# A change to a kernel

A Trainium2 kernel in raw Bass. Each change is traced through the code before it is run; then its result is given, and at the end why.

## The inputs

The reference program's inputs, by name, type and shape:

~~~text
x: float32 [12500, 256]
src: int32 [200000]
dst: int32 [200000]
edge_weight: float32 [200000]
L0_gnn_W: float32 [2, 4, 256, 32]
L0_gnn_b: float32 [2, 4, 32]
L0_gnn_att: float32 [1, 4, 64]
L0_gnn_scale: float32 [2, 4, 32]
L0_gnn_offset: float32 [2, 4, 32]
L1_gnn_W_msg: float32 [512, 256]
L1_gnn_b_msg: float32 [256]
L1_gnn_W_upd: float32 [512, 256]
L1_gnn_b_upd: float32 [256]
L1_gnn_gamma: float32 [256]
L1_gnn_beta: float32 [256]
~~~

## The kernel

This version passes the check below. Parts that the changes do not touch are left out, as marked.

~~~python
import concourse.bass as bass
from concourse import mybir
from contextlib import ExitStack
f32 = mybir.dt.float32
i32 = mybir.dt.int32
bf16 = mybir.dt.bfloat16
ALU = mybir.AluOpType
ACT = mybir.ActivationFunctionType
AX = mybir.AxisListType
N = 12500
E = 200000
NT = 98
NP = 49
LASTR = N - 97 * 128
NROW = NT * 128
CH = 1563
CROWS = 1664
NS = 1664
NGT = NS // 4
NG = 407
NC = 13
NB = 100
LANES = 125
COLS = 16
CAP = 48
PW = 5 * CAP + 2
LROWS = 19
LC = LROWS * 128
ZROW = NT * LROWS
C_ID, C_IO, C_LT, C_PID, C_STEP, C_DUMP, C_BIG = 0, 128, 256, 384, 385, 398, 399
CW = 400
# ... lines 32 to 42 stand in the diff
T_ENDS = 5
T_STEP = T_ENDS + 4
T_CHUNK = T_STEP + 2
T_TILE = T_CHUNK + 1
T_FLAG = T_TILE + 7 + 5
T_FIRST = T_FLAG + 4
T_DONE = T_FIRST + 12 + 1
U_KEYS = {"u0": 4, "u1": 3}
U_EDGE = {"u0": 12, "u1": 12}
U_ROOT = 2 + 16
U_NORM = 7 + U_ROOT
U_X1 = 11 + U_ROOT + U_NORM
U_MID = U_X1 + 2
U_FIN = 5 + 2 * U_NORM
FIRSTS = [(2, c0, min(c0 + 4, NC)) for c0 in range(0, NC, 4)]
TABS = [(kind, c0, min(c0 + 4, NC)) for kind in range(2) for c0 in range(0, NC, 4)]
PARTS = [(c0, min(c0 + 4, NC)) for c0 in range(0, NC, 4)]
TABE = [(kind, c0, c1) for c0, c1 in PARTS for kind in range(2)]
SHARED = {"b_" + n: ("s_" + m, NB) for n, m in (("hs", "oh"), ("me", "pr"), ("mm", "rk"), ("rc", "L"), ("rv", "F"), ("s2", "O"), ("sc", "lb"),
                                                ("sq", "rec"), ("var", "e2"), ("xc", "eq"), ("z", "or"), ("y", "pay"))}
SHARED.update({"d_xt" + g: ("a_xt" + g, 16 * (13 if g == "0" else 12)) for g in "012"})
SHARED.update({"f_" + n: ("d_" + m, NP) for n, m in (("oh", "ar"), ("m", "hs"), ("acc", "me"), ("ag", "xc"), ("qe", "rv"),
                                                     ("ot", "s2"), ("re", "sc"), ("sq", "z"))})
SHARED.update({"g_" + n: ("d_" + m, NP) for n, m in (("re", "re"), ("at", "lk"), ("tr", "u"), ("mm", "mm"), ("sq", "sq"), ("add", "x"),
                                                     ("r1", "rc"), ("v1", "var"), ("h", "as"))})
SHARED.update({"g_gm": ("a_gm", NP)})
SHARED.update({"g_" + n: ("b_" + n, NP) for n in ("rn", "sr", "r2", "v2")})
SHARED.update({"g_" + n: ("b_" + m, 2 * NP) for n, m in (("n1", "nm"), ("b1", "bn"), ("a1", "ag"))})
SHARED.update({f"f_g{g + 4}": (f"e_g{g}", 64 * ((NG - g + 3) // 4)) for g in range(4)})
SHARED.update({"ump": ("u0p", 2 * 1600), "u1p": ("e_d", NG), "ufp": ("tp", 3 + len(TABE)), "umv": ("tb", T_DONE), "u_w": ("u_l", 96)})
def wait(e, sem, v):
    if isinstance(v, int):
        if v > 0:
            e.wait_ge(sem, v)
    else:
        e.wait_ge(sem, v)
def drive(e, total, u, body, head=1, tail=0):
    for j in range(total):
        body(j, j % u, j // u)
def looped(e, total, body, tail=0):
    body(0, 0, 0)
    with e.Fori(1, total - tail) as i:
        body(i, 0, i)
    for j in range(total - tail, total):
        body(j, 0, j)
def owned(g):
    for j in (g // 8 - 1, g // 8):
        if 0 <= j < NP and g - 8 * j < 12:
            yield j, g - 8 * j
LAST_ROW = [33 * (p + 1) + 11 for p in range(NP)]
# ... lines 93 to 101 left out
        start, per = hurry.get(p, (steps, 1))
        for o in range(steps):
            g = first[p] + (o if o < start else start + (o - start) // per)
            at.setdefault(g, []).append((p, o))
    return at
AT_B = placed(FIRST_B, B_STEPS, {NP - 5: (14, 2), NP - 4: (8, 2), NP - 3: (0, 2), NP - 2: (0, 3)})
AT_F = placed(FIRST_F, F_STEPS, {NP - 4: (8, 2), NP - 3: (0, 2), NP - 2: (0, 3)})
def dense(g, at):
    return at.get(g, ())
def sorting(e, body):
    for j in range(NB + 3):
        body(j, j % 4, j // 4, j < NP)
def uses(i, g, d, u):
    return i + ((g - d) // u + 1)
def gate(e, s):
    e.sem_inc(s, 1)
def uses2(i, g, d):
    return i * 2 + ((g - d) // 2 + 1)
def known(j, *conditions):
    return isinstance(j, int) and any(f(j) for f in conditions)
def gnn(nc, x, xT, src, dst, srcB, dstB, ewB, dst0, W0, b0, att, scale, offset, Wm, bm, Wu, bu, gam, bet, cst, out):
    ctx = ExitStack()
    with ctx:
        def sb(name, shape, dt=f32):
            return ctx.enter_context(nc.sbuf_tensor(name, shape, dt))
        sems = {}
        def S(name):
            name = SHARED[name][0] if name in SHARED else name
            if name not in sems:
                sems[name] = ctx.enter_context(nc.semaphore("q_" + name))
            return sems[name]
        def base(name):
            return SHARED[name][1] if name in SHARED else 0
        def waitn(e, name, v):
            if not isinstance(v, int) or v > 0:
                e.wait_ge(S(name), v + base(name))
        def dram(name, shape, dt=f32):
            return nc.dram_tensor(name, shape, dt).ap()
        srcT = dram("d_src", (CROWS, 128), i32)
        dstT = dram("d_dst", (CROWS, 128), i32)
        d_tile = dram("d_tile", (NC, 128), i32)
        d_t = dram("d_t", (NROW, 256))
        d_l = dram("d_l", ((ZROW + 1) * 256,))
        rows_l = d_l.rearrange("(a b) -> a b", b=256)
        runs_l = d_l.rearrange("(a b c) -> a b c", b=CAP, c=2)
        acc0 = dram("d_acc0", (NROW + 128, 256))
        acc1 = dram("d_acc1", (NROW + 128, 256))
        d_xp = dram("d_xp", (NROW, 256))
        d_x1 = dram("d_x1", (NROW, 256))
        d_p = dram("d_p", (NROW, 256))
# ... lines 152 to 157 stand in the diff
        tabD = sb("tabD", [128, NGT, 4], i32)
        tabN = sb("tabN", [128, NGT, 4])
        tabS = sb("tabS", [128, NGT, 4], i32)
        tabK = sb("tabK", [128, NGT, 4])
        has = sb("has", [128, NT])
        c = sb("cstb", [128, CW])
        ats = sb("ats", [128, NT, 4])
        trow = sb("trow", [NC, 128], i32)
        trowE = sb("trowE", [NC, 128], i32)
        zer = sb("zer", [128, 256])
        flg = sb("flg", [128, 1], i32)
        ident = c[:, C_ID:C_ID + 128]
        iota = c[:, C_IO:C_IO + 128]
        ltri = c[:, C_LT:C_LT + 128]
        ones = sb("ones", [128, 128])
        onesb = sb("onesb", [3, 128], bf16)
        b3 = sb("b3", [3, 3, 256], bf16)
        w0 = sb("w0", [128, 2, 256])
        attb = sb("attb", [128, 256])
        scb = sb("scb", [128, 256])
        ofb = sb("ofb", [128, 256])
        A = sb("arena", [128, AW])
        small = sb("small", [128, 4, 112])
        wm = sb("wm", [128, 2, 512])
        wut = sb("wut", [128, 2, 256])
        bbt = sb("bbt", [128, 256])
        def carve(buf, start=0):
            at = [start]
            def take(*shape):
                n = 1
                for s in shape:
                    n *= s
                v = buf[:, at[0]:at[0] + n]
                at[0] += n
                assert at[0] <= buf.shape[1], at[0]
                if len(shape) == 1:
                    return v
                names = "abcd"[:len(shape)]
                return v.rearrange(f"p ({' '.join(names)}) -> p {' '.join(names)}",
                                   **{k: s for k, s in zip(names, shape)})
            return take
        PS = [ctx.enter_context(nc.psum_tensor(f"ps{i}", [128, 512], f32)) for i in range(8)]
        s_const, s_w, s_pad, s_tab, s_dl = (S(n) for n in ("const", "w", "pad", "tab", "dl"))
        s_A = S("A")
        s_Ap, s_At, s_tl = (S(n) for n in ("Ap", "At", "tl"))
        s_gate = {q.engine: S(f"gate{n}") for n, q in enumerate((nc.gpsimd, nc.vector, nc.scalar, nc.sync))}
        def go(e):
            gate(e, s_gate[e.engine])
        def q4(ap):
            return ap.rearrange("p (a b) -> p a b", a=4)
        def q2(ap):
            return ap.rearrange("p (a b) -> p a b", a=2)
        def b16(v):
            return v.bitcast(bf16)
# ... lines 212 to 222 stand in the diff
        tileA = take(1600).bitcast(i32)
        dst_i = take(1600).bitcast(i32)
        gS = take(NC, 128)
        gD = take(NC, 128)
        g13, h13 = (v[:, 0:NC * NT].rearrange("p (a b) -> p a b", a=NC) for v in (junk, junk2))
        flat = big[:, :, :].rearrange("p a b -> p (a b)")
        take = carve(flat, 8000 + 3456 + 2 * NC * 128)
        tfp = grid(b16(take(1600)), 2)
        payp = b16(take(8000)).rearrange("p (c a t) -> p c a t", a=5, t=2)
        iotaB = b16(take(64))
        msk = grid(b16(take(120)), COLS - 1)
        idb = b16(take(64))
        ngb = b16(take(64))
        ltb = b16(take(64))
        take = carve(flat)
        OHS = [b16(take((NT * COLS + 32) // 2)) for _ in range(4)]
        LB = [b16(take(NT // 2)) for _ in range(2)]
        PR = [grid(b16(take(NT * COLS // 2)), NT) for _ in range(2)]
        EQ = [grid(b16(take(120)), COLS - 1) for _ in range(2)]
        RK = grid(b16(take(COLS)), 2)
        OHR = grid(b16(take(CAP * COLS // 2)), CAP)
        PAY = [grid(b16(take(COLS * PW // 2)), PW) for _ in range(2)]
        REC = [take(2 * CAP) for _ in range(4)]
        take(9856 - 9762)
        take(1600)
        vt = take(1600)
        def ohs(v):
            return v[:, 0:NT * COLS].rearrange("p (c n) -> p c n", n=NT)
        def twos(v):
            return v.rearrange("p c (n t) -> p c n t", t=2)
        take = carve(A)
        padi = take(128).bitcast(i32)
        cnt = take(100)
        before = take(100)
        diag = take(100)
        thr, first, rows, part, lower, flag, wide = (take(1) for _ in range(7))
        ri = take(1).bitcast(i32)
        st, fi, la, nf, bA, bB, dC = (take(100) for _ in range(7))
        st_i, fi_i, la_i, le_i = (take(100).bitcast(i32) for _ in range(4))
        tS, cS, tfl = (take(NC) for _ in range(3))
        cI, tI = (take(NC).bitcast(i32) for _ in range(2))
        dbi = take(100).bitcast(i32)
        dbase = take(100)
        lim, tl, cm, ncnt, nrow, ovA, ovE, ovF, over = (take(1) for _ in range(9))
        offi = [take(1).bitcast(i32) for _ in range(4)]
        nci = take(1).bitcast(i32)
        nri = take(1).bitcast(i32)
        dg, nsr, fsl = (take(100) for _ in range(3))
        tSe, cSe, tfe = (take(NC) for _ in range(3))
# ... lines 272 to 277 left out
        take = carve(A, top)
# ... lines 279 to 284 left out
        take = carve(A, 7680)
        gR = take(NC, 256)
        take = carve(A, 7680)
        edge = take(NC, 128)
        past = b16(take(NC * 64))
        take = carve(A, 11008)
# ... lines 291 to 293 left out
        take = carve(A)
# ... lines 295 to 312 left out
        take = carve(A)
# ... lines 314 to 316 left out
        take = carve(tabE[:, :, :, :].rearrange("p a b c -> p (a b c)"))
# ... lines 318 to 329 left out
        take = carve(big[:, :, :].rearrange("p a b -> p (a b)"))
# ... lines 331 to 333 left out
        ukf, uct, ufl, udk, uwc = (take(1) for _ in range(5))
        uki, uk2, uix = (take(1).bitcast(i32) for _ in range(3))
        uG, uQ, uM, uO = (take(256) for _ in range(4))
        uE, uL = take(128), take(128)
        vA, vX, vN, vT, vC, vS, vH = (take(256) for _ in range(7))
        vY, vV = take(128), take(128)
        vPQ = take(512)
        v1, v2, v3, v4, v5 = (take(4) for _ in range(5))
        v6 = take(4).bitcast(i32)
        def pair(t, j):
            return t[bass.ds(j * 256, 256), :].rearrange("(b p) c -> p b c", p=128)
        def sm(g, a, n):
            return small[:, g % 4, a:a + n]
        def sb2(p, a, n):
            return small[:, 2 + p % 2, a:a + n]
        def bc2(ap):
            return ap.unsqueeze(1).to_broadcast([128, 2, ap.shape[1]])
        hb = [128, 2, 4, 32]
        b4 = [128, 4, 128]
        def h4(ap):
            return ap.rearrange("p b (h d) -> p b h d", h=4)
        def bh(ap):
            return ap.rearrange("p (b h) -> p b h", b=2)
        def four(rows, j):
            return rows[j // 32:j // 32 + 1, j % 32 * 4:j % 32 * 4 + 4]
        def done(j, last, lag=0):
            return isinstance(j, int) and not 0 <= j - lag < last
        block = ctx.enter_context(nc.Block())
        def stored_own(e):
            for g in range(2):
                e.wait_ge(S(f"d_st{g}"), 16 * (25 - g))
        def stored_p(e):
            e.wait_ge(S("b_s3"), 16 * NP)
        def stored_b(e):
            stored_own(e)
            stored_p(e)
            e.wait_ge(S("b_s1"), 16 * NP)
            e.wait_ge(S("b_s4"), 16 * NP)
        def finished(e):
            for g in range(3):
                e.wait_ge(S(f"g_st{g}"), 16 * (18 if g == 0 else 16))
        def unsorted(e, name, body):
            r = e.alloc_register(name)
            e.load([r], flg[0:1, 0:1])
            with e.If_ne(r, 0):
                body()
        @block.sync
        def _(e):
            e.dma_start(c[:, :], cst).then_inc(s_const, 16)
            e.dma_start(dst_i[0:125, :], dst.rearrange("(p c) -> p c", p=125)).then_inc(s_dl, 16)
# ... lines 384 to 390 stand in the diff
                e.dma_start(t[1562:1563, 0:64], s[1562 * 128:E].rearrange("(a b) -> a b", a=1)).then_inc(s_tab, 16)
            e.wait_ge(s_pad, 3)
            for t, q in ((dstT, padi), (srcT, zer[:, 0:128].bitcast(i32))):
                e.dma_start(t[1562:1563, 64:128], q[0:1, 0:64]).then_inc(s_tab, 16)
                e.dma_start(t[1563:1664, :], q[0:101, :]).then_inc(s_tab, 16)
            e.dma_start(dsB[0:LANES, :], dstB).then_inc(S("s_ind"), 16)
            e.dma_start(dbi, dst0.rearrange("(a b) -> a b", a=1).to_broadcast([128, 100])).then_inc(S("s_ind"), 16)
            for k in range(2):
                for o in range(2):
                    e.dma_start(w0[:, k, o * 128:(o + 1) * 128].rearrange("p (h d) -> p h d", h=4),
                                W0[o, :, k * 128:(k + 1) * 128, :].rearrange("h p d -> p h d")).then_inc(s_w, 16)
            for o in range(2):
                e.dma_start(attb[:, o * 128:(o + 1) * 128].rearrange("p (h d) -> p h d", h=4),
                            att[0:1, :, o * 32:(o + 1) * 32].to_broadcast([128, 4, 32])).then_inc(s_w, 16)
            e.dma_start(scb[:, :], scale.rearrange("(a o) h d -> a (o h d)", a=1).to_broadcast([128, 256])).then_inc(s_w, 16)
            e.dma_start(ofb[:, :], offset.rearrange("(a o) h d -> a (o h d)", a=1).to_broadcast([128, 256])).then_inc(s_w, 16)
            def loadt(p, buf, j, g):
                waitn(e, p + "_mm", j - 3)
                if known(j, lambda j: j == NP - 1):
                    e.dma_start(buf[g % 4][:, :, 0:128 + LASTR],
                                xT.rearrange("(k p) n -> p k n", p=128)[:, :, j * 256:N]).then_inc(S(f"{p}_xt{g % 4}"), 16)
# ... lines 412 to 422 stand in the diff
            e.dma_start(trow[:, :], d_tile).then_inc(s_tl, 16)
            e.dma_start(wm[:, :, 0:256], Wm[0:256, :].rearrange("(k p) n -> p k n", p=128)).then_inc(s_w, 16)
            e.dma_start(wm[:, :, 256:512], Wm[256:512, :].rearrange("(k p) n -> p k n", p=128)).then_inc(s_w, 16)
            e.dma_start(wut[:, :, :], Wu[0:256, :].rearrange("(k p) n -> p k n", p=128)).then_inc(S("w2"), 16)
            e.dma_start(bbt[:, :], bet.rearrange("(a n) -> a n", a=1).to_broadcast([128, 256])).then_inc(S("w2"), 16)
            e.dma_start(nxt_i[0:124, :], dst[1600:E].rearrange("(p c) -> p c", c=1600)[:, 0:1],
                        allow_slow_non_contiguous=True).then_inc(s_dl, 16)
            e.dma_start(nxt_i[124:125, :], dst[E - 1:E].rearrange("(a c) -> a c", a=1)).then_inc(s_dl, 16)
            def load(j, g, i):
                if j == 8:
                    e.wait_ge(s_A, A_LOC)
                    e.dma_start(d_loc.rearrange("(c p) n -> p c n", p=128), gD).then_inc(S("lc"), 16)
                if j + 2 < NP:
                    loadt("a", XT0, j + 2, g + 2)
                q = j - 3
                if q >= 0:
                    waitn(e, "a_gm", q + 1)
                    e.dma_start(pair(d_t, q), TS[q % 4]).then_inc(S(f"a_ts{q % 4}"), 16)
            drive(e, NP + 3, 4, load, tail=5)
            e.wait_ge(S("tb"), T_TILE)
            e.wait_ge(s_tl, 32)
            e.dma_start(d_tile.rearrange("c p -> p c"), tIe, allow_slow_non_contiguous=True).then_inc(s_tl, 16)
            e.wait_ge(s_tl, 48)
            e.dma_start(trowE[:, :], d_tile).then_inc(s_tl, 16)
            e.wait_ge(S("tb"), T_DONE)
            def columns(j):
                waitn(e, "d_mm", j - 2)
                n = 256 if j < NP - 1 else 128 + LASTR
                e.dma_start(XT0B[j % 3][:, :, 0:n], xT.rearrange("(k p) n -> p k n", p=128)[:, :, j * 256:j * 256 + n])\
                 .then_inc(S(f"d_xt{j % 3}"), 16)
            columns(0)
            columns(1)
            for g in range(E_END):
                for j, o in owned(g):
                    if o == 0 and j + 2 < NP:
                        columns(j + 2)
                    if o == 5:
                        waitn(e, f"d_st{j % 2}", 16 * (j // 2))
                        if j < NP - 1:
                            e.dma_start(X0[j % 2], pair(x, j)).then_inc(S(f"d_in{j % 2}"), 16)
                        else:
                            e.dma_start(X0[j % 2][:, 0, :], x[j * 256:j * 256 + 128, :]).then_inc(S(f"d_in{j % 2}"), 16)
                            e.dma_start(X0[j % 2][0:LASTR, 1, :], x[j * 256 + 128:N, :]).then_inc(S(f"d_in{j % 2}"), 16)
                    if o == 11:
                        waitn(e, "d_x", j + 1)
                        e.dma_start(pair(d_xp, j), X0[j % 2]).then_inc(S(f"d_st{j % 2}"), 16)
                for p, o in dense(g, AT_B):
                    if o == 0:
                        waitn(e, f"d_st{p % 2}", 16 * (p // 2 + 1))
                        waitn(e, "b_s1", 16 * (p - 1))
# ... lines 473 to 512 left out
        def _(e):
# ... lines 514 to 516 left out
            e.wait_ge(s_A, A_ROW)
# ... lines 518 to 520 left out
            e.wait_ge(s_A, A_CHUNK)
# ... lines 522 to 767 left out
                if o == 1:
                    waitn(e, "g_mm", p)
                    waitn(e, "g_tr", p + 1)
                    for b in range(2):
                        a = e.activation(AT[:, 2 * b:2 * b + 2, :], q4(PG[:, :])[:, 2 * b:2 * b + 2, :], ACT.Copy,
                                         scale=has[:, 2 * p + b:2 * p + b + 1])
                    a.then_inc(S("g_at"), 1)
                if o == 4:
                    waitn(e, "g_h", p + 1)
                    e.activation(u, u, ACT.Relu).then_inc(S("g_re"), 1)
                if o == 7:
                    waitn(e, "g_v1", p + 1)
                    e.activation(sm(p, 100, 2), sm(p, 98, 2), ACT.Sqrt).then_inc(S("g_sq"), 1)
                if o == 9:
                    waitn(e, "g_a1", 2 * (p + 1))
                    waitn(e, "g_rn", p + 1)
                    for b in range(2):
                        e.activation(u[:, b, :], u[:, b, :], ACT.Identity,
                                     bias=sm(p, 104 + b, 1), scale=sm(p, 102 + b, 1)).then_inc(S("g_n1"), 1)
                if o == 14:
                    waitn(e, "g_v2", p + 1)
                    e.activation(sm(p, 50, 2), sm(p, 48, 2), ACT.Sqrt).then_inc(S("g_sr"), 1)
                if o == 16:
                    waitn(e, "g_rm", p + 1)
                    for b in range(2):
                        e.activation(u[:, b, :], u[:, b, :], ACT.Identity,
                                     bias=sm(p, 54 + b, 1), scale=sm(p, 52 + b, 1)).then_inc(S("g_n2"), 1)
            for g in range(F_END):
                if g + 1 < NG:
                    onehot(g + 1)
                for p, o in dense(g, AT_F):
                    node1(p, o)
                if g < NG:
                    waitn(e, "f_m", 2 * (g + 1))
                    e.activation(G1[g % 8], G1[g % 8], ACT.Relu).then_inc(S("f_re"), 1)
        @block.tensor
        def _(e):
            e.wait_ge(s_pad, 3)
            e.wait_ge(s_A, A_M)
            e.matmul(PS[6][0:NT + 1, 0:1], before[0:125, 0:NT + 1], ones[0:125, 0:1], start=True, stop=True).then_inc(s_Ap, 1)
            e.wait_ge(s_const, 16)
            e.wait_ge(s_A, A_CNT)
            e.matmul(PS[7][:, 0:NT + 1], ones[0:NT + 1, :], diag[0:NT + 1, 0:NT + 1], start=True, stop=True).then_inc(s_Ap, 1)
            def block(n):
                kind, c0, c1 = (TABS + FIRSTS)[n]
                e.wait_ge(s_A, A_LOC + 1)
                waitn(e, "a_re", NP)
                wait(e, s_At, n - 1)
                for cc in range(c0, c1):
                    v = (gD, gS)[kind][:, cc, :] if kind < 2 else nf[:, cc:cc + 1].to_broadcast([128, 128])
# ... lines 818 to 824 stand in the diff
                for k in range(2):
                    e.matmul(o, t[:, k, b * 128:(b + 1) * 128], w0[:, k, c0:c0 + 128], start=(k == 0), stop=False)
                return e.matmul(o, onesb[0:3, :], b3[0:3, 0, c0:c0 + 128], start=False, stop=True)
            e.wait_ge(S("s_prep"), S_PREP)
            def sort(j, g, i, a):
                h = g % 2
                if not done(j, NB):
                    waitn(e, "s_lb", j - 1)
                    t = tfp[0:LANES, j * COLS:j * COLS + COLS, 0]
                    b15 = [LANES, COLS, COLS - 1]
                    o = grid(PS[h][:, 256:496], COLS - 1)
                    e.matmul(o, idb[0:LANES, :], t[:, 0:COLS - 1].unsqueeze(1).to_broadcast(b15), start=True, stop=False)
                    e.matmul(o, ngb[0:LANES, :], t.unsqueeze(2).to_broadcast(b15), start=False, stop=False)
                    e.matmul(o, idb[0:LANES, :], msk[0:LANES], start=False, stop=True)
                    waitn(e, "s_oh", j + 1)
                    for k in range(COLS):
                        m = e.matmul(PS[h][:, 0:NT], ltb[0:LANES, :], OHS[g][0:LANES, k * NT:(k + 1) * NT],
                                     start=(k == 0), stop=(k == COLS - 1))
                    m.then_inc(S("s_L"), 1)
                if not done(j, NB, 1):
                    q = 1 - h
                    waitn(e, "s_rk", j - 2)
                    waitn(e, "s_eq", j)
                    waitn(e, "s_pr", j)
                    o = grid(PS[2 + q][:, 0:7 * COLS], 7)
                    e.matmul(o, idb[0:LANES, :], EQ[q][0:LANES, :, 0:7], start=True, stop=False)
                    e.matmul(o, idb[0:LANES, :], EQ[q][0:LANES, :, 7:14], start=False, stop=False)
                    e.matmul(o[:, :, 0:1], idb[0:LANES, :], EQ[q][0:LANES, :, 14:15], start=False, stop=False)
                    for k in range(NT // 7):
                        m = e.matmul(o, idb[0:LANES, :], PR[q][0:LANES, :, 7 * k:7 * k + 7], start=False, stop=(k == NT // 7 - 1))
                    m.then_inc(S("s_F"), 1)
                if a:
                    waitn(e, "a_re", j - 1)
                    waitn(e, f"a_xt{g}", 16 * uses(i, g, 0, 4))
                    for b in range(2):
                        m = half(PS[6 + h][:, b * 128:(b + 1) * 128], XT0[g], b, 128, 0)
                    m.then_inc(S("a_mm"), 1)
                if not done(j, NB, 2):
                    waitn(e, "s_rec", j - 3)
                    waitn(e, "s_pay", j - 1)
                    for k in range(COLS):
                        for f, n, o in ((0, 2 + 2 * CAP, 0), (2 + 2 * CAP, 2 * CAP, 2), (2 + 4 * CAP, CAP, 2 + CAP)):
                            m = e.matmul(PS[4 + h][:, o:o + n], OHS[(g - 2) % 4][0:LANES, k * NT:k * NT + 128],
                                         PAY[h][0:LANES, k, f:f + n], start=(k == f == 0), stop=(k == COLS - 1 and n == CAP))
                    m.then_inc(S("s_O"), 1)
                if 0 <= j - 52 < len(TABS + FIRSTS):
                    block(j - 52)
            sorting(e, sort)
            e.wait_ge(s_At, len(TABS + FIRSTS))
            e.wait_ge(s_w, 16 * 10)
# ... lines 875 to 1006 left out
                def final(j, g, i):
                    waitn(e, "u_m", 32 * (NT + 1 + j))
                    for k in range(2):
                        e.transpose(PS[4][:, k * 128:(k + 1) * 128], vX[:, k * 128:(k + 1) * 128], ident)
                    for k in range(2):
                        m = e.transpose(PS[4][:, (2 + k) * 128:(3 + k) * 128], vA[:, k * 128:(k + 1) * 128], ident)
                    m.then_inc(S("ufp"), 1)
                    waitn(e, "ufv", j * U_FIN + 1)
                    for k in range(4):
                        e.matmul(PS[5][:, 0:256], vPQ[:, k * 128:(k + 1) * 128], WU[:, k, :], start=(k == 0), stop=False)
                    bias(PS[5][:, 0:256], 2).then_inc(S("ufp"), 1)
                looped(e, NT, final)
            unsorted(e, "pe_u", slow)
        @block.vector
        def _(e):
            n = [0]
            def A1(ins):
                n[0] += 1
                ins.then_inc(s_A, 1)
                e.wait_ge(s_A, n[0])
            m = [0]
            def P1(ins):
                m[0] += 1
                ins.then_inc(S("s_prep"), 1)
                e.wait_ge(S("s_prep"), m[0])
            L = slice(0, LANES)
            e.wait_ge(s_const, 16)
            A1(e.tensor_scalar(thr, c[:, C_PID:C_PID + 1], 128.0, None, ALU.mult))
            P1(e.tensor_copy(ltb, ltri))
            P1(e.tensor_copy(idb, ident))
            P1(e.tensor_scalar(ngb, ident, -1.0, None, ALU.mult))
            P1(e.tensor_copy(iotaB, iota))
            b15 = [128, COLS, COLS - 1]
            P1(e.tensor_tensor(msk, iota[:, 0:COLS - 1].unsqueeze(1).to_broadcast(b15),
                               iota[:, 0:COLS].unsqueeze(2).to_broadcast(b15), ALU.is_ge))
            P1(e.tensor_scalar(msk, msk, 1000.0, None, ALU.mult))
            P1(e.tensor_scalar(tl, c[:, C_PID:C_PID + 1], float(LC), None, ALU.mult))
            P1(e.tensor_copy(ends[:, 0:1], tl))
            P1(e.tensor_scalar(lim, tl, float(LC - CAP), None, ALU.add))
            e.wait_ge(s_dl, 16)
            A1(e.tensor_copy(first[0:125, :], dst_i[0:125, 0:1]))
            A1(e.tensor_scalar(before[0:125, :], c[0:125, C_IO:C_IO + 100], 128.0, first[0:125, :], ALU.mult, ALU.is_gt))
            assert n[0] == A_M
            e.wait_ge(s_Ap, 1)
            A1(e.tensor_scalar(rows[0:NT + 1, :], PS[6][0:NT + 1, 0:1], -1.0, 0.0, ALU.add, ALU.max))
            A1(e.tensor_copy(ri[0:NT + 1, :], rows[0:NT + 1, :]))
            assert n[0] == A_ROW
            e.wait_ge(S("s_in"), 16)
            P1(e.tensor_scalar(tileA[L], srB[L], 7, None, ALU.arith_shift_right))
# ... lines 1056 to 1071 stand in the diff
                               accum_out=part[0:NT + 1, :]))
            A1(e.scalar_tensor_tensor(lower[0:NT + 1, :], rows[0:NT + 1, :], 1600.0, part[0:NT + 1, :], ALU.mult, ALU.add))
            A1(e.tensor_scalar(diag[0:NT + 1, :], c[0:NT + 1, C_ID:C_ID + 100], lower[0:NT + 1, :], None, ALU.mult))
            assert n[0] == A_CNT
            e.wait_ge(s_Ap, 2)
            A1(e.tensor_copy(st[:, 0:NT + 1], PS[7][:, 0:NT + 1]))
            A1(e.tensor_copy(st_i[:, 0:NT + 1], st[:, 0:NT + 1]))
            assert n[0] == A_FLAG
            A1(e.tensor_tensor(dC[:, 0:NT], st[:, 1:NT + 1], st[:, 0:NT], ALU.subtract))
            A1(e.tensor_scalar(has[:, :], dC[:, 0:NT], 0.0, None, ALU.is_gt))
            A1(e.tensor_scalar(bB[:, 0:NT], dC[:, 0:NT], 127.0, None, ALU.add))
            A1(e.tensor_copy(la_i[:, 0:NT], bB[:, 0:NT]))
            A1(e.tensor_scalar(le_i[:, 0:NT], la_i[:, 0:NT], 7, None, ALU.arith_shift_right))
            A1(e.tensor_copy(la[:, 0:NT], le_i[:, 0:NT]))
            A1(e.memset(bA, 0.0))
            A1(e.tensor_copy(bA[:, 1:NT], la[:, 0:NT - 1]))
            a, b = bA, bB
            for k in range(7):
                d = 1 << k
                A1(e.tensor_copy(b[:, 0:d], a[:, 0:d]))
                A1(e.tensor_tensor(b[:, d:NT], a[:, d:NT], a[:, 0:NT - d], ALU.add))
                a, b = b, a
            A1(e.scalar_tensor_tensor(fi[:, 0:NT], a[:, 0:NT], -128.0, st[:, 0:NT], ALU.mult, ALU.add))
            A1(e.tensor_tensor(dC[:, 1:NT], fi[:, 1:NT], fi[:, 0:NT - 1], ALU.subtract))
            b13 = [128, NC, NT - 1]
            A1(e.tensor_tensor(g13[:, :, 0:NT - 1], a[:, 1:NT].unsqueeze(1).to_broadcast(b13),
                               c[:, C_STEP:C_STEP + NC].unsqueeze(2).to_broadcast(b13), ALU.is_le))
            A1(e.tensor_tensor(h13[:, :, 0:NT - 1], g13[:, :, 0:NT - 1], dC[:, 1:NT].unsqueeze(1).to_broadcast(b13), ALU.mult))
            A1(e.tensor_reduce(tS, g13[:, :, 0:NT - 1], AX.X, ALU.add))
            A1(e.tensor_reduce(cS, h13[:, :, 0:NT - 1], AX.X, ALU.add))
            A1(e.tensor_copy(tI, tS))
            A1(e.scalar_tensor_tensor(tfl, c[:, C_STEP:C_STEP + NC], 128.0, cS, ALU.mult, ALU.add))
            A1(e.tensor_scalar(cS, tfl, float(E), None, ALU.min))
            A1(e.tensor_scalar(cS, cS, 0.0, None, ALU.max))
            A1(e.tensor_copy(cI, cS))
            assert n[0] == A_CHUNK
            b98 = [128, NC, NT]
            A1(e.tensor_tensor(g13, a[:, 0:NT].unsqueeze(1).to_broadcast(b98),
                               c[:, C_STEP:C_STEP + NC].unsqueeze(2).to_broadcast(b98), ALU.is_equal))
            A1(e.tensor_reduce(nf[:, 0:NC], g13, AX.X, ALU.max))
            A1(e.tensor_scalar(nf[:, 0:NC], nf[:, 0:NC], -1.0, 1.0, ALU.mult, ALU.add))
            A1(e.tensor_scalar(fsl[:, 0:NT], c[:, C_IO:C_IO + NT], -16.5, -27.5, ALU.mult, ALU.add))
            A1(e.tensor_tensor(fsl[:, 0:NT], fsl[:, 0:NT], a[:, 0:NT], ALU.add))
            A1(e.tensor_tensor(fsl[:, 0:NT], fsl[:, 0:NT], la[:, 0:NT], ALU.add))
            A1(e.tensor_reduce(ovF, fsl[:, 0:NT], AX.X, ALU.max))
            A1(e.tensor_scalar(ovF, ovF, 0.0, None, ALU.is_gt))
            A1(e.tensor_scalar(tfl, tS, 128.0, None, ALU.mult))
            e.wait_ge(S("s_pc"), 1)
            P1(e.tensor_tensor(wB[L], wB[L], payp[L, :, 1, 0], ALU.subtract))
            assert m[0] == P_W1
            e.wait_ge(S("s_ind"), 32)
            P1(e.tensor_copy(dbase, dbi))
            b100 = [LANES, NB, COLS]
# ... lines 1125 to 1136 stand in the diff
            P1(e.tensor_tensor(edge, iota.unsqueeze(1).to_broadcast([128, NC, 128]), tSe.unsqueeze(2).to_broadcast([128, NC, 128]), ALU.add))
            def edges_in():
                e.wait_ge(S("Ag0"), 16 * NC)
                A1(e.tensor_tensor(gD, gD.bitcast(i32), tfl.unsqueeze(2).to_broadcast([128, NC, 128]), ALU.subtract))
                assert n[0] == A_LOC
# ... lines 1142 to 1147 stand in the diff
                P1(e.memset(OHS[g][:, NT * COLS:], 0.0))
            assert m[0] == S_PREP
            def sort(j, g, i, a):
                h = g % 2
                q = j - 1
                f = TS[q % 4][:, :, 0:128]
                if j == 5:
                    edges_in()
                if not done(j, NB, 2):
                    waitn(e, "s_or", j - 2)
                    waitn(e, "s_F", j - 1)
                    with nc.allow_low_precision("counts below 256"):
                        e.tensor_reduce(RK[L], grid(PS[2 + h][L, 0:7 * COLS], 7).unsqueeze(2).to_broadcast([LANES, COLS, 2, 7]),
                                        AX.X, ALU.add)\
                         .then_inc(S("s_rk"), 1)
                if not done(j, NB):
                    waitn(e, "s_O", j - 3)
                    b49 = [LANES, COLS, NT // 2, 2]
                    e.tensor_tensor(twos(ohs(OHS[g][L])), iotaB[L, 0:NT].rearrange("p (n t) -> p n t", t=2).unsqueeze(1).to_broadcast(b49),
                                    tfp[L, bass.ds(j * COLS, COLS), :].unsqueeze(2).to_broadcast(b49), ALU.is_equal).then_inc(S("s_oh"), 1)
                if 0 <= q < NP:
                    waitn(e, "a_ar", q)
                    waitn(e, "a_re", q + 1)
                    e.tensor_tensor(UN, f, bc2(attb[:, 128:256]), ALU.mult).then_inc(S("a_u"), 1)
                if not done(j, NB, 2):
                    waitn(e, "s_pay", j - 2)
                    waitn(e, "s_rk", j - 1)
                    b24 = [LANES, COLS, CAP // 2, 2]
                    e.tensor_tensor(twos(OHR[L]), iotaB[L, 0:CAP].rearrange("p (n t) -> p n t", t=2).unsqueeze(1).to_broadcast(b24),
                                    RK[L].unsqueeze(2).to_broadcast(b24), ALU.is_equal)\
                     .then_inc(S("s_or"), 1)
                if not done(j, NB, 1):
                    waitn(e, "s_F", j - 2)
                    waitn(e, "s_lb", j)
                    e.tensor_tensor(PR[1 - h][L], ohs(OHS[(g - 1) % 4][L]),
                                    LB[1 - h][L, :].unsqueeze(1).to_broadcast([LANES, COLS, NT]), ALU.mult).then_inc(S("s_pr"), 1)
                if 0 <= q < NP:
                    waitn(e, "a_u", q + 1)
                    e.tensor_reduce(bh(sm(q, 0, 8)), h4(UN), AX.X, ALU.add).then_inc(S("a_ar"), 1)
                if not done(j, NB, 2):
                    waitn(e, "s_O", j - 3)
                    waitn(e, "s_or", j - 1)
                    b5 = [LANES, COLS, 5, CAP // 2, 2]
                    e.tensor_tensor(PAY[h][L, :, 2:PW].rearrange("p c (a n t) -> p c a n t", a=5, t=2),
                                    twos(OHR[L]).unsqueeze(2).to_broadcast(b5),
                                    payp[L, bass.ds((j - 2) * COLS, COLS)].unsqueeze(3).to_broadcast(b5), ALU.mult).then_inc(S("s_pay"), 1)
                if 0 <= q < NP:
                    waitn(e, "a_gm", q - 3)
                    waitn(e, "a_ar", q + 1)
                    e.scalar_tensor_tensor(sm(q, 16, 8), sm(q, 0, 8), 0.2, sm(q, 0, 8), ALU.mult, ALU.max).then_inc(S("a_lk"), 1)
# ... lines 1198 to 1206 left out
            T1(e.tensor_tensor(ncnt[B], run[B], tl[B], ALU.subtract))
# ... lines 1208 to 1210 left out
            T1(e.tensor_scalar(upto[B], c[B, C_LT:C_LT + NT], nrow[B], nrow[B], ALU.mult, ALU.subtract))
            assert m[0] == T_ENDS
# ... lines 1213 to 1217 left out
            assert m[0] == T_STEP
# ... lines 1219 to 1222 left out
            assert m[0] == T_CHUNK
            T1(e.tensor_copy(tIe, both[:, :, 1]))
            assert m[0] == T_TILE
            T1(e.tensor_tensor(made[B], ends[B, 1:NB + 1], ends[B, 0:NB], ALU.subtract))
# ... lines 1227 to 1241 left out
            assert m[0] == T_FLAG
            e.wait_ge(S("s_sc"), 16 * NB)
            for n, (c0, c1) in enumerate(PARTS):
# ... lines 1245 to 1251 left out
                assert n or m[0] == T_FIRST
# ... lines 1253 to 1256 left out
            assert m[0] == T_DONE
# ... lines 1258 to 1276 left out
            def own(j, o):
# ... lines 1278 to 1289 left out
                if o == 4:
# ... lines 1291 to 1293 left out
                    e.tensor_tensor(h4(FS(j)), h4(FS(j)), bh(sm(j % 2, 40, 8)).unsqueeze(3).to_broadcast(hb), ALU.subtract)\
# ... lines 1295 to 1315 left out
            def node(p, o):
# ... lines 1317 to 1329 left out
                if o == 2:
# ... lines 1331 to 1334 left out
                    e.tensor_tensor(h4(XC1), h4(VV), bh(sb2(p, 40, 8)).unsqueeze(3).to_broadcast(hb), ALU.subtract).then_inc(S("b_xc"), 1)
# ... lines 1336 to 1459 left out
            def slow():
# ... lines 1461 to 1477 left out
                def norm(U, buf, to, n, eps):
# ... lines 1479 to 1486 left out
                    U(e.tensor_tensor(heads(vC), heads(buf), wide(v1), ALU.subtract))
# ... lines 1488 to 1492 left out
                def edges(name, key, other):
                    def one(j, g, i):
# ... lines 1495 to 1502 left out
                        assert at[0] == U_KEYS[name]
# ... lines 1504 to 1508 left out
                        U(e.tensor_tensor(udk[L], c[L, C_DUMP:C_DUMP + 1], ukf[L], ALU.subtract))
# ... lines 1510 to 1521 left out
                        assert at[0] == U_EDGE[name], at
                    looped(e, 1600, one)
                edges("u0", uS, uD)
                def middle(j, g, i):
# ... lines 1526 to 1536 left out
                    U(e.tensor_tensor(h1(vC[:, 0:128]), h1(vV), v1.unsqueeze(2).to_broadcast(hd), ALU.subtract))
# ... lines 1538 to 1545 left out
                    assert at[0] == U_X1, at
# ... lines 1547 to 1552 left out
                    assert at[0] == U_MID, at
                looped(e, NT, middle)
                edges("u1", uD, uS)
                def final(j, g, i):
# ... lines 1557 to 1568 left out
                    assert at[0] == U_FIN, at
# ... lines 1570 to 1574 left out
def constants():
# ... lines 1576 to 1578 left out
    c[:, C_ID:C_ID + 128] = np.eye(128)
# ... lines 1580 to 1608 left out
~~~

## The check

Each version is built for the chip and then run in the instruction-level simulator with its race detector on. The run must end, and the outputs must be finite and agree with the reference within bounds. A version can fail by a data race, a semaphore race, a deadlock, NaN or inf, wrong values, a read of memory that it has not written, or a refusal by the build. The simulator fills memory that was never written with NaN and refuses most reads of bytes that still belong to an earlier tile. The race detector takes semaphore waits and drains, with what follows from them, as order. Queue order serves between TensorE's matmuls and transposes, except in the row-tile case below; on another engine it does not order a compute instruction's write after an earlier compute instruction's read, whatever the distance. It also counts as data races, when nothing orders them, two engines on one PSUM bank and 32-partition quadrant, reads included; two matmuls from different row tiles of one tiling mode into one bank and quadrant; and two Pool instructions in which different Q7 cores both read or both write the same 16 partitions, the cores being counted from each operand's start partition. A wait on an engine's compute instruction covers its earlier compute instructions. Most reads of SBUF or PSUM bytes last written under another tensor's name are refused, padding included.

## Change 1, to the kernel above

~~~diff
--- before.py
+++ after.py
@@ -32,11 +32,12 @@
 AW = 12032
 A_M = 3
 A_ROW = A_M + 2
-A_CNT = A_ROW + 2 + 5 + 4
+A_SPLIT = A_ROW + 1 + 7
+A_CNT = A_SPLIT + 4
 A_FLAG = A_CNT + 2
 A_TILE = A_FLAG + 8 + 14 + 2 + 4 + 1
 A_CHUNK = A_TILE + 4
-A_BIAS = A_CHUNK + 9 + 2 * 5 + 1
+A_BIAS = A_CHUNK + 9
 A_LOC = A_BIAS + 1
 P_TILE, P_NODE, P_W1, P_DST, P_W2 = 10, 11, 12, 14, 16
 S_PREP = P_W2 + 2 + 6
@@ -152,6 +153,7 @@
         d_q = dram("d_q", (NROW, 256))
         d_u = dram("d_u", (NROW, 256))
         d_loc = dram("d_loc", (NS, 128))
+        d_b3 = dram("d_b3", (3, 3, 256), bf16)
         srcF, dstF = (t.rearrange("a b -> (a b)").rearrange("(a b c) -> a b c", b=128, c=1) for t in (srcT, dstT))
         big = sb("big", [128, NT + 1, 256])
         tabE = sb("tabE", [128, NGT, 2, 4])
@@ -212,11 +214,10 @@
         def grid(v, n):
             return v.rearrange("p (a b) -> p a b", b=n)
         take = carve(big[:, :, :].rearrange("p a b -> p (a b)"))
-        brow = take(3, 256)
-        bpart = take(3, 256)
-        brem = take(3, 256)
-        bsum = take(3, 256)
-        bbf = take(3, 128).bitcast(bf16)
+        brow = take(3, 2)
+        bpart = take(3, 2)
+        bsp = take(9).bitcast(bf16).rearrange("p (k n c) -> p k n c", k=3, c=2)
+        take(3456 - 21)
         row_i = take(1600).bitcast(i32)
         junk = take(1600)
         junk2 = take(1600)
@@ -384,7 +385,7 @@
             e.dma_start(srB[0:LANES, :], srcB).then_inc(S("s_in"), 16)
             for n, b in enumerate((b0.rearrange("(a o) h d -> a (o h d)", a=1), bm.rearrange("(a n) -> a n", a=1),
                                    bu.rearrange("(a n) -> a n", a=1))):
-                e.dma_start(brow[0:3, n, :], b.to_broadcast([3, 256])).then_inc(S("s_br"), 16)
+                e.dma_start(brow[:, n, :], b.rearrange("a (p c) -> (a p) c", c=2)).then_inc(S("s_br"), 16)
             e.dma_start(wB[0:LANES, :], ewB).then_inc(S("s_inw"), 16)
             for t, s in ((dstT, dst), (srcT, src)):
                 e.dma_start(t[0:1562, :], s[0:1562 * 128].rearrange("(a b) -> a b", b=128)).then_inc(s_tab, 16)
@@ -412,11 +413,16 @@
                 else:
                     e.dma_start(buf[g % 4], xT.rearrange("(k p) n -> p k n", p=128)[:, :, bass.ds(j * 256, 256)])\
                      .then_inc(S(f"{p}_xt{g % 4}"), 16)
+            e.wait_ge(s_A, A_SPLIT)
+            for k in range(3):
+                e.dma_start(d_b3[k:k + 1].rearrange("a n (p c) -> (a p) n c", c=2), bsp[:, k]).then_inc(S("s_bs"), 16)
             loadt("a", XT0, 0, 0)
             loadt("a", XT0, 1, 1)
             e.dma_start(rows_l[0:14 * 128, :].rearrange("(b p) c -> p b c", p=128),
                         zer[:, :].unsqueeze(1).to_broadcast([128, 14, 256])).then_inc(S("s_lz"), 16)
             e.dma_start(rows_l[14 * 128:ZROW + 1, :], zer[0:ZROW + 1 - 14 * 128, :]).then_inc(S("s_lz"), 16)
+            e.wait_ge(S("s_bs"), 48)
+            e.dma_start(b3[:, :, :], d_b3).then_inc(S("s_b3"), 16)
             e.wait_ge(s_A, A_TILE)
             e.dma_start(d_tile.rearrange("c p -> p c"), tI, allow_slow_non_contiguous=True).then_inc(s_tl, 16)
             e.wait_ge(s_tl, 16)
@@ -818,7 +824,7 @@
                     m = e.transpose(PS[6 + n % 2][:, (cc - c0) * 128:(cc - c0 + 1) * 128], v, ident)
                 m.then_inc(s_Ap, 1)
             e.wait_ge(s_w, 16 * 8)
-            e.wait_ge(s_A, A_BIAS)
+            e.wait_ge(S("s_b3"), 16)
             def bias(o, n):
                 return e.matmul(o, onesb[0:3, :], b3[0:3, n, :], start=False, stop=True)
             def half(o, t, b, c0, n):
@@ -1056,16 +1062,14 @@
             assert m[0] == P_TILE
             P1(e.tensor_scalar(srB[L], srB[L], 127, None, ALU.bitwise_and))
             assert m[0] == P_NODE
-            def split(k):
-                A1(e.tensor_copy(bbf[0:3], brow[0:3]))
-                A1(e.tensor_copy(bpart[0:3], bbf[0:3]))
-                A1(e.tensor_tensor(brow[0:3], brow[0:3], bpart[0:3], ALU.subtract))
-                A1(e.tensor_scalar(brem[0:3], bpart[0:3], c[0:3, C_ID + k:C_ID + k + 1], None, ALU.mult))
-                A1(e.tensor_tensor(bsum[0:3], bsum[0:3], brem[0:3], ALU.add))
             A1(e.memset(onesb[:, :], 1.0))
-            A1(e.memset(bsum[0:3], 0.0))
             e.wait_ge(S("s_br"), 48)
-            split(0)
+            for k in range(3):
+                A1(e.tensor_copy(bsp[:, k], brow))
+                if k < 2:
+                    A1(e.tensor_copy(bpart, bsp[:, k]))
+                    A1(e.tensor_tensor(brow, brow, bpart, ALU.subtract))
+            assert n[0] == A_SPLIT
             e.wait_ge(S("Ar"), 16)
             A1(e.tensor_copy(junk2[0:NT + 1, :], row_i[0:NT + 1, :]))
             A1(e.tensor_scalar(junk[0:NT + 1, :], junk2[0:NT + 1, :], thr[0:NT + 1, :], 0.0, ALU.is_lt, ALU.add,
@@ -1125,12 +1129,9 @@
             P1(e.tensor_tensor(grid(dsB[L].bitcast(f32), COLS), grid(dsB[L], COLS), dbase[L].unsqueeze(2).to_broadcast(b100), ALU.subtract))
             assert m[0] == P_DST
             P1(e.tensor_scalar(junk[L], dsB[L].bitcast(f32), 255.0, 0.0, ALU.is_gt, ALU.add, accum_out=wide[L]))
-            split(1)
             e.wait_ge(S("s_pc"), 4)
             P1(e.tensor_tensor(wB[L], wB[L], payp[L, :, 3, 0], ALU.subtract))
             assert m[0] == P_W2
-            split(2)
-            A1(e.tensor_copy(b3[:, :, :], bsum[0:3]))
             assert n[0] == A_BIAS
             P1(e.tensor_scalar(tSe, c[:, C_STEP:C_STEP + NC], c[:, C_PID:C_PID + 1], None, ALU.subtract))
             e.wait_ge(S("s_pc"), 5)
@@ -1142,6 +1143,7 @@
                 e.wait_ge(S("Ag1"), 16 * NC)
                 A1(e.tensor_copy(gS, gS.bitcast(i32)))
             e.wait_ge(S("s_pc"), 6)
+            e.wait_ge(S("s_bs"), 48)
             for h in range(2):
                 P1(e.memset(PAY[h][:, :, 0:2], 1.0))
             for g in range(4):
~~~

### Trace

1. Hunks in order.
- Constants: `A_SPLIT = A_ROW + 1 + 7` is new, `A_CNT = A_SPLIT + 4`, `A_BIAS = A_CHUNK + 9`.
- DRAM: `d_b3` (3,3,256) bf16.
- Carve of `big`: `brow` and `bpart` become [128,3,2]; `bsp` is 9 words as bf16 [128,3,3,2]; a filler `take(3456 - 21)`; `brem`, `bsum` and `bbf` go.
- Sync: `brow` loads now span 128 partitions; a wait on `A_SPLIT`, three DMAs bsp→d_b3 on `s_bs`, then a wait on 48 and d_b3→b3 on `s_b3`.
- Tensor: the wait on `A_BIAS` becomes a wait on `s_b3` 16.
- Vector: the split runs in one place; `split(1)`, `split(2)` and the copy into `b3` go; a wait on `s_bs` 48 is added before the last memsets.

2. Counts of `s_A`. Up to `A_M`: thr, first, before = 3. Then rows and ri give 5 = `A_ROW`. `memset(onesb)` gives 6. The split does three instructions for k=0 (9), three for k=1 (12), one for k=2 (13). `A_SPLIT` = 5+1+7 = 13, so the assert holds. junk2, junk, lower and diag give 17 = `A_CNT`. From `A_CHUNK`: g13, nf, nf, three fsl, two ovF and tfl make 9, which is `A_BIAS`. The next A1 is `gD` in `edges_in`, giving `A_LOC = A_BIAS + 1`. P1 instructions were neither added nor removed, so `S_PREP` stands. The counts close.

3. Carve. Old: four times 768 plus 3*128 = 3456 words. New: 6+6+9 = 21, filler 3435, total 3456. `row_i` and everything after keep their offsets. SBUF does not grow. `bsp` is 18 bf16 = 3*3*2, so `(k n c)` with k=3, c=2 gives n=3.

4. Shapes of the `brow` load. `b` is [1,256]; `"a (p c) -> (a p) c"` with c=2 gives [128,2], strides 2 and 1, and `brow[:, n, :]` is [128,2]. All 128 partitions and all three n are written before `e.wait_ge(S("s_br"), 48)`, which is the full count of three DMAs. The vector reads `brow` only after it, so nothing unwritten is read.

5. Arithmetic of the split. k=0: bsp0 = bf16(b), bpart = fp32 of it, brow = b − bsp0. k=1 repeats on the remainder, k=2 rounds the last remainder. `b3` row k holds part k, and `onesb[0:3]` against `b3[0:3, n, :]` sums the three. The index is p*2+c on both the load and the store. The old code built the same sum through a diagonal mask. Each step is an A1, which waits on its own increment, so the read-after-write gap that the Trainium skill warns of between consecutive Vector instructions is covered. Operands are SBUF, all from partition 0.

6. The store `d_b3[k:k+1].rearrange("a n (p c) -> (a p) n c", c=2)`. Source [1,3,256] becomes [128,3,2] with strides 2, 256, 1, matching `bsp[:, k]`. Can `a` and `p` be merged when a's stride is 768 and p spans 256? Since a has one entry, its stride addresses nothing and the merged dim is stride 2, count 128. Whether the rearrange accepts it is the builder's matter; no printed line refuses it. The dtypes are bf16 on both sides, so no cast is asked of a Sync DMA, and the SBUF side takes its partitions from dim 0. The last dim is contiguous, two elements. The three stores hit disjoint rows of `d_b3`.

7. Is `d_b3` read before it is written? Sync issues the three stores after `e.wait_ge(s_A, A_SPLIT)`, so bsp is complete. Then `e.wait_ge(S("s_bs"), 48)` precedes the load. The skill says queue order alone does not order two DMAs, and the full increment does; 48 is the full count of three. `b3` has no other printed writer, and the load fills all [3,3,256].

8. Does the new wait on sync make a cycle? Vector needs for count 13: `s_const`, `s_dl` 16, `s_in`, `s_br`, all issued by sync earlier in its order; and `s_Ap` 1, whose matmul waits for `s_pad` 3 and `A_M`. Sync already waits for `s_pad` 3 before this point. No gather (`Ar`) is needed, because `A_SPLIT` lies before `e.wait_ge(S("Ar"), 16)`. The vector's later wait on `s_bs` needs only sync past `A_SPLIT`. Tensor's wait on `s_b3` comes after its second matmul, and sync reaches that DMA without waiting for anything later of tensor: `loadt` for j=0 and 1 has `j - 3` negative, so no wait. No cycle.

9. What went with tensor's wait on `A_BIAS`? It ordered the memset of `onesb`: that is count 6, and `s_b3` follows from `A_SPLIT` 13, so it is still covered. It also ordered the vector's reads of `PS[6]` (`rows`) and `PS[7]` (`st`, after `A_CNT`) against tensor's `a_mm` writes to `PS[6 + h]`. `A_SPLIT` comes before the `PS[7]` read. Could the j=1 matmul collide? Between the new wait and `e.wait_ge(S("s_prep"), S_PREP)` stand only function definitions, and the last P1 comes after `assert n[0] == A_BIAS` on the vector. So `S_PREP` covers both reads.

10. Reuse of `big` words 0 to 20. `OHS[0]` occupies words 0 to 799. Its tail memset touches elements 1568 to 1599, words 784 to 799, clear of bsp. The first full write is `s_oh` at j=0, on the vector, after `e.wait_ge(S("s_bs"), 48)`. The DMA reads of bsp have completed by then. LB, PR and the rest begin at word 3200, beyond 21. The `brow` loads finished before the split. Closed.

11. Semaphores. `s_bs` and `s_b3` are new names, absent from `SHARED`; `b_s3` is a different key. They start at 0 and each has one group of increments, with waits at the full value. Two more are used; the total stands partly in lines left out, so it cannot be formed. Moving `loadt` and the `s_lz` zeroing behind a wait only delays them; their consumers wait on their semaphores.

12. Weighing. No fault was found. The riskiest new access is the vector overwriting `OHS[0]` while the stores from `bsp` read the same words; `e.wait_ge(S("s_bs"), 48)` before the memsets closes it. The residual doubts are the merge of a unit dim in `(a p)` and the semaphore total. The forecast is that the version passes.

Verdict before the run: it passes the check (chance of passing: 83 in 100).

### Result

The version passed the check.

## Why change 1 passed

A near version failed with a data race:

~~~text
RaceCondition: Single-core race (core 0)
WRITE(big) without proper synchronization with prior op READ(big) that updates q_s_bs to 16, but this WRITE only waited on q_s_bs >= 0. The prior op is SDMA packets on HWDGE queue of SP (qSPDynamicHW) engines 0,1,2,3,4,5,6,7,8,9,10,11,12,13,14,15 (#25 on engine 0).
Prior Instruction I-79 :  SP DMACopy wait:S[q_A]>=13 out=[dt.bfloat16@d_b3_set:[[2, 128], [256, 3], [1, 2]]] in=[dt.bfloat16@big_set+24:[[50688, 128], [2, 3], [1, 2]]] queue=qSPDynamicHW mode=Copy oob_is_err=True cce_op=AluOpType.bypass single_packet=False ant_dge_precooked=True  update:S[q_s_bs]+=16
[cut]
~~~

From that version to this one:

~~~diff
--- before.py
+++ after.py
@@ -1144,4 +1144,5 @@
                 A1(e.tensor_copy(gS, gS.bitcast(i32)))
             e.wait_ge(S("s_pc"), 6)
+            e.wait_ge(S("s_bs"), 48)
             for h in range(2):
                 P1(e.memset(PAY[h][:, :, 0:2], 1.0))
~~~

The place that could most easily break is the reuse of `big`. `bsp` starts after `brow` and `bpart`, at word 12 (bf16 element 24), and ends at word 20. `OHS[0]` is carved from word 0 and covers words 0 to 799. The three stores into `d_b3` read `bsp` by DMA, and Vector later writes those words when `sort` makes the one-hots (`s_oh`, j = 0).

The added `e.wait_ge(S("s_bs"), 48)` on Vector, before the last memsets, keeps it right: three stores of 16 make 48, so all reads are done.

The near version lacks only that line. Its message names I-79, the first store, reading `big_set+24`, exactly where `bsp` begins, and a WRITE of `big` that "only waited on q_s_bs >= 0". The writer's id is cut; the `s_oh` instruction is the likely one, since the tail memset touches words 784 to 799 and `PAY` lies beyond word 3200.

The wait on 48 in Sync did not order Vector. Before the change no DMA read that scratch: Vector split and summed it itself. The deciding rule is in the message, and the Trainium skill's DMA page agrees that only the full increment shows completion.

On a chip. No chip run of this version is shown, and a pass in the simulator leaves that open.

The trace in hindsight. The forecast was right. Step 10 decided it: it found `bsp` under `OHS[0]`, set the `s_oh` write at j = 0 against the stores, and closed it with the Vector wait on 48. The recount gives 13 for `A_SPLIT`, 17 for `A_CNT`, nine from `A_CHUNK` to `A_BIAS`, and 3456 words for the carve. The pass settles step 6's doubt about merging `(a p)`; the message prints the very pattern, `[[2, 128], [256, 3], [1, 2]]`. It also settles step 11's semaphore total, which rested on left-out lines.

To carry over. When a change makes a DMA read scratch that shares an arena with later buffers, check that the engine which overwrites those bytes itself waits for the full completion count, directly or through a chain, and not only the queue that issued the DMA.
